# A change to a kernel

A Trainium2 kernel in raw Bass. Each change is traced through the code before it is run; then its result is given, and at the end why.

## The inputs

The reference program's inputs, by name, type and shape:

~~~text
r_dense: float32 [2048, 13]
r_sparse_idx: int32 [2048, 26]
L0_rec_emb_tables: float32 [26, 12500, 64]
L0_rec_dw1: float32 [13, 64]
L0_rec_db1: float32 [64]
L0_rec_dw2: float32 [64, 64]
L0_rec_db2: float32 [64]
L0_rec_ow1: float32 [2079, 512]
L0_rec_ob1: float32 [512]
L0_rec_ow2: float32 [512, 256]
L0_rec_ob2: float32 [256]
L0_rec_ow3: float32 [256, 128]
L0_rec_ob3: float32 [128]
L0_rec_ow4: float32 [128, 1]
L0_rec_ob4: float32 [1]
~~~

## The kernel

This version passes the check below. Parts that the changes do not touch are left out, as marked.

~~~python
from contextlib import ExitStack
import numpy as np
import concourse.bass as bass
from concourse import mybir
F32 = mybir.dt.float32
I32 = mybir.dt.int32
U8 = mybir.dt.uint8
U32 = mybir.dt.uint32
ALU = mybir.AluOpType
ACT = mybir.ActivationFunctionType
P = 128
GROUPS = [(0, 4), (4, 8), (8, 12), (12, 13)]
BATCHES = [(0, 4), (4, 8), (8, 12), (12, 14), (14, 15), (15, 16)]
LAST = BATCHES[-1][0]
SP_OWN = [2, 5, 7, 9, 11, 13, 15]
HELD = 32
ACT_OWN = [6, 10, 14]
ACT_ROWS = 16
OWN = SP_OWN + ACT_OWN
LAST_GROUPS = [(0, 4), (4, 8), (8, 10), (10, 12), (12, 13)]
def kernel_body(
    nc: bass.Bass,
# ... lines 23 to 38 left out
):
    ND, B = dense_t.shape
    D = dw1.shape[1]
    H1, H2, H3 = ow1.shape[1], ow2.shape[1], ow3.shape[1]
    TILES = B // P
    NF = idx.shape[2]
    NP = NF // 2
    SLOTS = NF + 1
    NDELTA = (SLOTS - 1) // 2
    NPAIR = SLOTS * NDELTA
    QUAD = 32
    PC = 3
    PR = ow1_pairs.shape[0] // PC
    M1, M2 = H1 // P, H2 // P
    CHUNK = 512
    RING = 4
    NG = len(GROUPS)
    N = max(b - a for a, b in BATCHES) * P
    SETS = P // QUAD
    HALF = QUAD // 2
    GCOLS = SETS * SLOTS
    assert PR * PC >= NPAIR + 1 and PR <= P and 2 * D == P and H3 == P and H1 == CHUNK and GROUPS[-1][1] == NP
    assert TILES == BATCHES[-1][1] == 16
    with ExitStack() as ctx:
        def sb(name, shape, dt=F32):
            return ctx.enter_context(nc.sbuf_tensor(name, shape, dt))
        def psum(name, shape):
            return ctx.enter_context(nc.psum_tensor(name, shape, F32))
        def sem(name):
            return ctx.enter_context(nc.semaphore(name))
        tr_ps = psum("tr_ps", [P, 2, CHUNK])
# ... lines 70 to 81 left out
        feat = [sb(f"feat{i}", [P, NP, P]) for i in range(2)]
# ... lines 83 to 101 left out
        h1t = [sb(f"h1t{i}", [P, M1, N]) for i in range(2)]
# ... lines 103 to 125 left out
        feat_act = sem("feat_act")
        feat_dve = sem("feat_dve")
        dense_slot = sem("dense_slot")
        slots_act = sem("slots_act")
        slots_dve = sem("slots_dve")
        gram_done = sem("gram_done")
        gram_copied = sem("gram_copied")
# ... lines 133 to 144 left out
        upper_out = sem("upper_out")
# ... lines 146 to 151 left out
        last_l1 = sem("last_l1")
        last_h1 = sem("last_h1")
        last_l2 = sem("last_l2")
        last_h2 = [sem(f"last_h2_{k}") for k in range(M2)]
        last_l3 = sem("last_l3")
        last_h3 = sem("last_h3")
        last_l4 = sem("last_l4")
        last_y = sem("last_y")
        own_in = sem("own_in")
        own_step = sem("own_step")
        own_rows = sem("own_rows")
        fetched = [sem(f"fetched{i}") for i in range(len(OWN))]
        w1_dram = ow1[D:D + NP * P, :].rearrange("(k p) n -> p k n", p=P)
        block = ctx.enter_context(nc.Block())
        def end_stage(t):
            if 4 <= t < 12:
                return divmod(t - 4, 4)
            return {12: (2, 0), 13: (2, 2), 14: (3, 2)}.get(t)
        def mid_stages(t):
            return {13: [(2, 1)], 14: [(2, 3), (3, 0), (3, 1)]}.get(t, [])
        def groups(t):
            return LAST_GROUPS if t == LAST else GROUPS
        def out_count(stage):
            return 4 * stage[0] + stage[1] + 1
        def upper_ps(b, s):
            if b == 3 and s < 2:
                return gram_ps[:, 2 + s, :]
            if b == 4:
                return l1_ps[0][:] if s == 1 else gram_ps[:, 3, :]
            return tr_ps[:, 1, :]
        def last_ps(s):
            return l1_ps[0][:] if s == 1 else tr_ps[:, 0 if s == 2 else 1, :]
        def two_ps(h, part):
            return ((tr_ps[:, 1, :], gram_ps[:, 3, :]), (l1_ps[0][:], tr_ps[:, 0, :]))[h][part]
        def two_move(h, part, q):
            rows_q = slice(q * QUAD, (q + 1) * QUAD)
            n = HALF // 2
            src = two_ps(h, part)[rows_q, 0:n * 2 * SLOTS].rearrange("p (j c g) -> p j c g", c=2, g=SLOTS)[:, :, q - 2, :]
            dst = gram_ps[rows_q, h, part * n * QUAD:(part + 1) * n * QUAD].rearrange(
                "p (j g) -> p j g", g=QUAD)[:, :, 0:SLOTS]
            return dst, src
        def last_turned(c):
            return (tr_ps[0:PR, 0, 0:P], tr_ps[0:PR, 1, 0:P], l1_ps[0][0:PR, 0:P])[c]
        def pair_of(t, k):
            return own[:, OWN.index(t), :] if t in OWN and k == NP - 1 else emb[:, t % RING, k, :]
        def landed(t, n):
            a, b = GROUPS[n]
            return 16 * sum(2 * (b - a) - (n == NG - 1 and s in OWN) for s in range(t % RING, t + 1, RING))
        table_bytes = table.rearrange("r d -> (r d)").bitcast(U8)
        def fetch(eng, engine_type, a, b):
            _, at = nc.values_load_multi_w_load_instructions(
                own_at[0:1, a:b], engines=(engine_type,), min_val=0, max_val=(table.shape[0] - 1) * 4 * D,
                skip_runtime_bounds_check_because="DVE has clamped the rows")
            for r in range(a, b):
                eng.dma_start(own[r % P:r % P + 1, r // P, D:2 * D].bitcast(U8),
                              table_bytes[bass.ds(at[r - a], 4 * D)].rearrange("(o d) -> o d", o=1)
                              ).then_inc(fetched[r // P], 16)
        def upper_cols(b):
            return (BATCHES[b][1] - BATCHES[b][0]) * P
        @block.sync
        def _(sp):
# ... lines 213 to 227 left out
            for b, (a, e) in enumerate(BATCHES):
                if a == LAST:
                    sp.wait_ge(last_y, 1)
                else:
                    sp.wait_ge(upper_out, 4 * b + 4)
                sp.dma_start(out[a * P:e * P, :].rearrange("b o -> o b"), y[:, a * P:e * P]).then_inc(out_stored, 16)
            sp.wait_ge(out_stored, 16 * len(BATCHES))
        @block.gpsimd
        def _(pool):
            for t in range(TILES):
                pool.wait_ge(rows_in, min(t, 1) + 1)
                for n, (a, b) in enumerate(GROUPS):
# ... lines 240 to 249 left out
                    for c in range(2 * a, 2 * b):
# ... lines 251 to 258 left out
                        pool.indirect_dma_start(
                            out=pair_of(t, c // 2)[:, c % 2 * D:(c % 2 + 1) * D], out_offset=None, in_=table,
                            in_offset=bass.IndirectOffsetOnAxis(ap=rows[:, t, c:c + 1], axis=0),
                        ).then_inc(last_gathered[(c // 2 - a) // 2] if t == LAST and n == 2 else gathered[t % RING][n], 16)
        @block.vector
        def _(dve):
            step = 0
            last_row = first_sb[:, 2 * NF:2 * NF + 1].bitcast(F32)
            for a, b in ((0, 1), (1, TILES)):
                if a == 0:
                    dve.wait_ge(first_in, 16)
                    r = first_sb[:, NF:2 * NF].rearrange("p (o c) -> p o c", o=1)
                else:
                    dve.wait_ge(idx_in, 16)
                    r = idx_raw[:, a:b, :]
                w, f = wrap[:, a:b, :], idx_f[:, a:b, :]
                base = first_sb[:, 0:NF].rearrange("p (o c) -> p o c", o=1).to_broadcast([P, b - a, NF])
                nc.vector.tensor_scalar(w, r, 0.0, float(V), ALU.is_lt, ALU.mult).then_inc(idx_step, 1)
                dve.wait_ge(idx_step, step + 1)
                nc.vector.scalar_tensor_tensor(out=f, in0=r, scalar=float(-V), in1=w,
                                               op0=ALU.max, op1=ALU.add).then_inc(idx_step, 1)
                dve.wait_ge(idx_step, step + 2)
                nc.vector.scalar_tensor_tensor(out=rows[:, a:b, :], in0=f, scalar=last_row, in1=base,
                                               op0=ALU.min, op1=ALU.add).then_inc(rows_in, 1)
                step += 2
            for i in range(2):
                nc.vector.memset(slots[i][:, :, :, SLOTS:QUAD], 0.0).then_inc(consts_in, 1)
                nc.vector.memset(pairs_b[i][:, NPAIR:NPAIR + 1], 1.0).then_inc(consts_in, 1)
                nc.vector.memset(pairs_b[i][:, NPAIR + 1:PC * PR], 0.0).then_inc(consts_in, 1)
            dve.wait_ge(own_in, 16)
            w, v_rows = own_f[:], table.shape[0] // NF
            nc.vector.tensor_scalar(w, own_raw[:], 0.0, float(V), ALU.is_lt, ALU.mult).then_inc(own_step, 1)
            dve.wait_ge(own_step, 1)
            nc.vector.scalar_tensor_tensor(out=w, in0=own_raw[:], scalar=float(-V), in1=w,
                                           op0=ALU.max, op1=ALU.add).then_inc(own_step, 1)
            dve.wait_ge(own_step, 2)
            nc.vector.tensor_scalar(w, w, float(V - 1), float((NF - 1) * v_rows), ALU.min, ALU.add).then_inc(own_step, 1)
            dve.wait_ge(own_step, 3)
            nc.vector.tensor_scalar(own_at[:], w, float(4 * D), None, ALU.mult).then_inc(own_rows, 1)
            dve.wait_ge(dense_w_in, 4 * 16)
            def evac_features(t, n):
                a, b = groups(t)[n]
                src = tr_ps[:, n % 2, 0:(b - a) * P].rearrange("p (k c) -> p k c", c=P)
                dve.wait_ge(transposed, t * NG + n + 1)
                nc.vector.tensor_copy(feat[t % 2][:, a:b, :], src).then_inc(feat_dve, 1)
            def group_slots(t, n):
                a, b = groups(t)[n]
                dve.wait_ge(transposed, t * NG + n + 1)
                for half, base in ((0, a), (1, NP + a)):
                    src = tr_ps[half * D:(half + 1) * D, n % 2, 0:(b - a) * P].rearrange(
                        "p (k c h j) -> p h j c k", k=b - a, h=2, j=HALF)
                    for h in range(2):
                        last = nc.vector.tensor_copy(slots[t % 2][h * D:(h + 1) * D, :, :, base:base + b - a], src[:, h])
                last.then_inc(slots_dve, 1)
            def pairs_copy(t):
                dve.wait_ge(pairs_turned, t + 1)
                nc.vector.tensor_copy(pairs[t % 2][:], tr_ps[0:PR, 0, 0:PC * P].rearrange(
                    "p (c b) -> p c b", b=P)).then_inc(pairs_in, 1)
            def hidden1_turn(t):
                dve.wait_ge(h1_turned, t + 1)
                b = sum(t >= e for _, e in BATCHES)
                c = (t - BATCHES[b][0]) * P
                nc.vector.tensor_copy(h1t[b % 2][:, :, c:c + P],
                                      l1_ps[t % 2][:].rearrange("p (m b) -> p m b", b=P)).then_inc(h1t_ready, 1)
            def gram_copies(t, half):
                dve.wait_ge(gram_done, 2 * t + half + 1)
                if half == 0 and t >= 1:
                    dve.wait_ge(gram_turned, t)
                for q in (2, 3):
                    rows_q = slice(q * QUAD, (q + 1) * QUAD)
                    src = gram_ps[rows_q, :, 0:SETS * GCOLS].rearrange(
                        "p (h k) (r c g) -> p h k r c g", h=2, r=SETS, c=SETS)[:, :, :, :, q, :]
                    dst = gram_c[rows_q].rearrange("p (h w k r) g -> p h w k r g", h=2, w=2, k=2)[:, :, half]
                    last = nc.vector.tensor_copy(dst, src)
                last.then_inc(gram_copied, 1)
            def turn_gram(t):
                dve.wait_ge(gram_copied, 4 * t + 4)
                if t >= 2:
                    dve.wait_ge(pairs_picked, t - 1)
                nc.vector.transpose(gram_b[t % 2][:, 0:SLOTS, :],
                                    gram_c[:].rearrange("p i g -> p g i")).then_inc(gram_turned, 1)
            def hidden2(b):
                n = upper_cols(b)
                dve.wait_ge(l2_done, 2 * b + 2)
                nc.vector.tensor_scalar(h2[:, 1, 0:n], upper_ps(b, 1)[:, 0:n], bias_sb[:, OB2 + 1:OB2 + 2], 0.0,
                                        ALU.add, ALU.max).then_inc(upper_out, 1)
            def last_group_slots(n):
                a, b = groups(LAST)[n]
                dve.wait_ge(transposed, LAST * NG + n + 1)
                src = tr_ps[0:D, n % 2, 0:(b - a) * P].rearrange("p (k c h j) -> p h j c k", k=b - a, h=2, j=HALF)
                for h in range(2):
                    last = nc.vector.tensor_copy(slots[LAST % 2][h * D:(h + 1) * D, :, :, a:b], src[:, h])
                last.then_inc(slots_dve, 1)
            def move_twos():
                for part in range(2):
                    dve.wait_ge(last_two, 2 * part + 2)
                    for h in range(2):
                        last = nc.vector.tensor_copy(*two_move(h, part, 3))
                last.then_inc(last_moved, 1)
            def turn_last_gram():
                dve.wait_ge(gram_done, 2 * LAST + 1)
                dve.wait_ge(last_moved, 2)
                src = gram_ps[:, 0:2, :].rearrange("p k (j g) -> p g (k j)", g=QUAD)[:, 0:SLOTS, :]
                nc.vector.transpose(gram_b[LAST % 2][:, 0:SLOTS, :], src).then_inc(gram_turned, 1)
            def pick_high_pairs():
                g = gram_b[LAST % 2]
                dve.wait_ge(gram_turned, LAST + 1)
                nc.vector.tensor_copy(g[:, SLOTS:SLOTS + NDELTA, SLOTS - NDELTA:SLOTS],
                                      g[:, 0:NDELTA, SLOTS - NDELTA:SLOTS]).then_inc(last_ext, 1)
                dve.wait_ge(last_ext, 1)
                flat = g[:].rearrange("p g f -> p (g f)")
                n = NDELTA + 1
                src = bass.AP(tensor=flat.tensor, offset=flat.offset + QUAD + n * (QUAD + 1),
                              ap=[flat.ap[0], [QUAD + 1, SLOTS - n], [QUAD, NDELTA]])
                nc.vector.tensor_copy(pairs_b[LAST % 2][:, n * NDELTA:NPAIR].rearrange("p (s d) -> p s d", d=NDELTA),
                                      src).then_inc(last_high, 1)
            def last_pairs_copy(c):
                dve.wait_ge(pairs_turned, LAST + 1 + c)
                nc.vector.tensor_copy(pairs[LAST % 2][:, c, :], last_turned(c)).then_inc(last_pairs_in[c], 1)
            def last_hidden2():
                dve.wait_ge(last_l2, 2)
                nc.vector.tensor_scalar(h2[:, 1, 0:P], last_ps(1)[:, 0:P], bias_sb[:, OB2 + 1:OB2 + 2], 0.0,
                                        ALU.add, ALU.max).then_inc(last_h2[1], 1)
            for t in range(LAST):
                if t >= 1:
# ... lines 384 to 388 left out
                    pairs_copy(t - 1)
                evac_features(t, 1)
                group_slots(t, 1)
                if t >= 1:
                    hidden1_turn(t - 1)
                for b, s in mid_stages(t):
                    if s == 1:
                        hidden2(b)
                evac_features(t, 3)
                group_slots(t, 3)
            gram_copies(14, 0)
            gram_copies(14, 1)
            turn_gram(14)
            pairs_copy(14)
            evac_features(15, 1)
            group_slots(15, 1)
            hidden1_turn(14)
            hidden2(4)
            evac_features(15, 3)
            group_slots(15, 3)
            last_group_slots(4)
            dve.wait_ge(slots_act, 2 * LAST + 3)
            evac_features(15, 4)
            move_twos()
            turn_last_gram()
            pick_high_pairs()
            last_pairs_copy(0)
            last_pairs_copy(2)
            last_hidden2()
        @block.scalar
        def _(act):
# ... lines 420 to 425 left out
            for c in range(B // CHUNK):
                cols = slice(c * CHUNK, (c + 1) * CHUNK)
                act.wait_ge(dense1_done, c + 1)
                nc.scalar.activation(dense_h[:, cols], gram_ps[0:D, c, :], ACT.Relu,
                                     bias=bias_sb[0:D, DB1:DB1 + 1]).then_inc(dense_h_ready, 1)
            for c in range(B // CHUNK):
# ... lines 432 to 435 left out
            act.wait_ge(dense_e_ready, B // CHUNK)
            def evac_features(t, n):
                a, b = groups(t)[n]
                src = tr_ps[:, n % 2, 0:(b - a) * P].rearrange("p (k c) -> p k c", c=P)
                act.wait_ge(transposed, t * NG + n + 1)
                nc.scalar.copy(feat[t % 2][:, a:b, :], src).then_inc(feat_act, 1)
            def group_slots(t, n):
                a, b = groups(t)[n]
                for half, base in ((0, a), (1, NP + a)):
                    src = tr_ps[half * D:(half + 1) * D, n % 2, 0:(b - a) * P].rearrange(
                        "p (k c h j) -> p h j c k", k=b - a, h=2, j=HALF)
                    for h in range(2):
                        last = nc.scalar.copy(slots[t % 2][h * D:(h + 1) * D, :, :, base:base + b - a], src[:, h])
                last.then_inc(slots_act, 1)
            def gram_copies(t, half):
                act.wait_ge(gram_done, 2 * t + half + 1)
                if half == 0 and t >= 1:
                    act.wait_ge(gram_turned, t)
                for q in (0, 1):
                    rows_q = slice(q * QUAD, (q + 1) * QUAD)
                    src = gram_ps[rows_q, :, 0:SETS * GCOLS].rearrange(
                        "p (h k) (r c g) -> p h k r c g", h=2, r=SETS, c=SETS)[:, :, :, :, q, :]
                    dst = gram_c[rows_q].rearrange("p (h w k r) g -> p h w k r g", h=2, w=2, k=2)[:, :, half]
                    last = nc.scalar.copy(dst, src)
                last.then_inc(gram_copied, 1)
            def pick_pairs(t):
                act.wait_ge(gram_turned, t + 1)
                g = gram_b[t % 2]
                nc.scalar.copy(g[:, SLOTS:SLOTS + NDELTA, SLOTS - NDELTA:SLOTS],
                               g[:, 0:NDELTA, SLOTS - NDELTA:SLOTS]).then_inc(gram_ext, 1)
                act.wait_ge(gram_ext, t + 1)
                flat = g[:].rearrange("p g f -> p (g f)")
                src = bass.AP(tensor=flat.tensor, offset=flat.offset + QUAD,
                              ap=[flat.ap[0], [QUAD + 1, SLOTS], [QUAD, NDELTA]])
                nc.scalar.copy(pairs_b[t % 2][:, 0:NPAIR].rearrange("p (s d) -> p s d", d=NDELTA), src).then_inc(
                    pairs_picked, 1)
            def hidden1(t):
                act.wait_ge(l1_done, t + 1)
                nc.scalar.activation(h1[t % 2][:], l1_ps[t % 2][:], ACT.Relu).then_inc(h1_ready, 1)
            def hidden2(b):
                n = upper_cols(b)
                act.wait_ge(l2_done, 2 * b + 1)
                nc.scalar.activation(h2[:, 0, 0:n], upper_ps(b, 0)[:, 0:n], ACT.Relu,
                                     bias=bias_sb[:, OB2:OB2 + 1]).then_inc(upper_out, 1)
            def hidden3(b):
                n = upper_cols(b)
                act.wait_ge(l3_done, b + 1)
                nc.scalar.activation(h3[:, 0:n], upper_ps(b, 2)[:, 0:n], ACT.Relu,
                                     bias=bias_sb[:, OB3:OB3 + 1]).then_inc(upper_out, 1)
            def result(b):
                n, c = upper_cols(b), BATCHES[b][0] * P
                act.wait_ge(l4_done, b + 1)
                nc.scalar.activation(y[0:1, c:c + n], upper_ps(b, 3)[0:1, 0:n], ACT.Identity,
                                     bias=bias_sb[0:1, OB4:OB4 + 1]).then_inc(upper_out, 1)
            def dense_slots(t):
                src = dense_e[:, t * P:(t + 1) * P].rearrange("p (c h j) -> p h j c", h=2, j=HALF)
                for h in range(2):
                    last = nc.scalar.copy(slots[t % 2][h * D:(h + 1) * D, :, :, NF], src[:, h])
                last.then_inc(dense_slot, 1)
            def upper_act(b, s):
                if s == 0:
                    hidden2(b)
                elif s == 2:
                    hidden3(b)
                elif s == 3:
                    result(b)
            def last_group_slots(n):
                a, b = groups(LAST)[n]
                act.wait_ge(transposed, LAST * NG + n + 1)
                src = tr_ps[D:2 * D, n % 2, 0:(b - a) * P].rearrange("p (k c h j) -> p h j c k", k=b - a, h=2, j=HALF)
                for h in range(2):
                    last = nc.scalar.copy(slots[LAST % 2][h * D:(h + 1) * D, :, :, NP + a:NP + b], src[:, h])
                last.then_inc(slots_act, 1)
            def move_twos():
                for part in range(2):
                    act.wait_ge(last_two, 2 * part + 2)
                    for h in range(2):
                        last = nc.scalar.copy(*two_move(h, part, 2))
                last.then_inc(last_moved, 1)
            def pick_low_pairs():
                act.wait_ge(gram_turned, LAST + 1)
                flat = gram_b[LAST % 2][:].rearrange("p g f -> p (g f)")
                n = NDELTA + 1
                src = bass.AP(tensor=flat.tensor, offset=flat.offset + QUAD,
                              ap=[flat.ap[0], [QUAD + 1, n], [QUAD, NDELTA]])
                nc.scalar.copy(pairs_b[LAST % 2][:, 0:n * NDELTA].rearrange("p (s d) -> p s d", d=NDELTA),
                               src).then_inc(last_low, 1)
            def last_pairs_copy(c):
                act.wait_ge(pairs_turned, LAST + 1 + c)
                nc.scalar.copy(pairs[LAST % 2][:, c, :], last_turned(c)).then_inc(last_pairs_in[c], 1)
            def last_hidden1(part):
                m = slice(2 * part, 2 * part + 2)
                act.wait_ge(last_l1, part + 1)
                src = (l1_ps[LAST % 2][:, 0:2 * P], gram_ps[:, 2, 0:2 * P])[part].rearrange("p (m b) -> p m b", b=P)
                nc.scalar.activation(h1t[1][:, m, 0:P], src, ACT.Relu).then_inc(last_h1, 1)
            def last_hidden2():
                act.wait_ge(last_l2, 1)
                nc.scalar.activation(h2[:, 0, 0:P], last_ps(0)[:, 0:P], ACT.Relu,
                                     bias=bias_sb[:, OB2:OB2 + 1]).then_inc(last_h2[0], 1)
            def fetch_some(i):
                a, b = (min(x * ACT_ROWS, len(ACT_OWN) * P) for x in (i, i + 1))
                if i == 0:
                    act.wait_ge(own_rows, 1)
                if a < b:
                    fetch(act, mybir.EngineType.Activation, len(SP_OWN) * P + a, len(SP_OWN) * P + b)
            def last_hidden3():
                act.wait_ge(last_l3, 1)
                nc.scalar.activation(h3[:, 0:P], last_ps(2)[:, 0:P], ACT.Relu,
                                     bias=bias_sb[:, OB3:OB3 + 1]).then_inc(last_h3, 1)
            def last_result():
                act.wait_ge(last_l4, 1)
                nc.scalar.activation(y[0:1, LAST * P:B], last_ps(3)[0:1, 0:P], ACT.Identity,
                                     bias=bias_sb[0:1, OB4:OB4 + 1]).then_inc(last_y, 1)
            for t in range(LAST):
                if t >= 1:
                    gram_copies(t - 1, 0)
                    if end_stage(t - 1):
                        upper_act(*end_stage(t - 1))
                evac_features(t, 0)
                group_slots(t, 0)
                if t >= 1:
                    gram_copies(t - 1, 1)
                    pick_pairs(t - 1)
                    hidden1(t - 1)
                dense_slots(t)
                for stage in mid_stages(t):
                    upper_act(*stage)
                fetch_some(2 * t)
                evac_features(t, 2)
                group_slots(t, 2)
                fetch_some(2 * t + 1)
            gram_copies(14, 0)
            hidden3(3)
            gram_copies(14, 1)
            result(3)
            evac_features(15, 0)
            group_slots(15, 0)
            pick_pairs(14)
            hidden1(14)
            dense_slots(15)
            hidden2(4)
            evac_features(15, 2)
            group_slots(15, 2)
            hidden3(4)
            result(4)
            last_group_slots(4)
            move_twos()
            pick_low_pairs()
            last_pairs_copy(1)
            last_hidden1(0)
            last_hidden1(1)
            last_hidden2()
            last_hidden3()
            last_result()
        @block.tensor
        def _(pe):
# ... lines 592 to 601 left out
            pe.wait_ge(dense_e_ready, B // CHUNK)
            def transposes(t, n):
                a, b = GROUPS[n]
                if n >= 2:
                    pe.wait_ge((slots_act, slots_dve)[n % 2], 2 * t + 1)
                if n == 1 and t >= 1 and end_stage(t - 1):
                    pe.wait_ge(upper_out, out_count(end_stage(t - 1)))
                if n == 2 and t >= 1:
                    pe.wait_ge(pairs_in, t)
                if n == 3 and mid_stages(t):
                    pe.wait_ge(upper_out, out_count(mid_stages(t)[0]))
                pe.wait_ge(gathered[t % RING][n], landed(t, n))
                if t in OWN and n == NG - 1:
                    pe.wait_ge(fetched[OWN.index(t)], 16 * P)
                for k in range(a, b):
                    last = nc.tensor.transpose(tr_ps[:, n % 2, (k - a) * P:(k - a + 1) * P], pair_of(t, k),
                                               ident_sb[:])
                last.then_inc(transposed, 1)
            def last_transposes(n):
                a, b = LAST_GROUPS[n]
                if n in (2, 3):
                    pe.wait_ge(last_gathered[n - 2], 32 * (b - a))
                else:
                    pe.wait_ge(gathered[LAST % RING][3], landed(LAST, NG - 1))
                    if LAST in OWN:
                        pe.wait_ge(fetched[OWN.index(LAST)], 16 * P)
                for k in range(a, b):
                    last = nc.tensor.transpose(tr_ps[:, n % 2, (k - a) * P:(k - a + 1) * P], pair_of(LAST, k),
                                               ident_sb[:])
                last.then_inc(transposed, 1)
            def turn_pairs(t, evacuated):
                pe.wait_ge(slots_act, evacuated)
                pe.wait_ge(pairs_picked, t + 1)
                for c in range(PC):
                    mm = nc.tensor.transpose(tr_ps[0:PR, 0, c * P:(c + 1) * P],
                                             pairs_b[t % 2][:, c * PR:(c + 1) * PR], ident_sb[:])
                mm.then_inc(pairs_turned, 1)
            def gram(t, half):
                if half == 0:
                    pe.wait_ge(dense_slot, t + 1)
                    pe.wait_ge(slots_act, 2 * t + 2)
                    pe.wait_ge(slots_dve, 2 * t + 2)
                    if t == 14:
                        pe.wait_ge(upper_out, out_count((3, 1)))
                if 2 * t + half > 0:
                    pe.wait_ge(gram_copied, 4 * t + 2 * half)
                for j in range(half * HALF // 2, (half + 1) * HALF // 2):
                    for h in range(2):
                        x = slots[t % 2][h * D:(h + 1) * D, j]
                        bank, r = 2 * h + j // SETS % 2, j % SETS
                        mm = nc.tensor.matmul(gram_ps[:, bank, r * GCOLS:(r + 1) * GCOLS],
                                              x.rearrange("p c f -> p (c f)"), x[:, :, 0:SLOTS],
                                              start=True, stop=True)
                mm.then_inc(gram_done, 1)
            def features1(t, a, b):
                for n in range(a, b):
# ... lines 658 to 664 left out
                    else:
                        if n in (1, 9):
                            pe.wait_ge(feat_act, 2 * t + 1 + n // 9)
                        if n in (5, 13):
                            pe.wait_ge(feat_dve, 2 * t + 1 + n // 13)
                        if t == 0 and n % 4 == 1:
                            pe.wait_ge(w1_in[n // 4], 16)
                        nc.tensor.matmul(l1_ps[t % 2][:], feat[t % 2][:, n - 1, :], w1_sb[:, n - 1, :],
                                         start=False, stop=False)
            def pairs1(t):
                if t == 0:
                    pe.wait_ge(w1p_in, 16)
                pe.wait_ge(pairs_in, t + 1)
                for c in range(PC):
                    mm = nc.tensor.matmul(l1_ps[t % 2][:], pairs[t % 2][:, c, :], w1p_sb[:, c, :],
                                          start=False, stop=c == PC - 1)
                mm.then_inc(l1_done, 1)
            def turn_hidden1(t):
                pe.wait_ge(h1_ready, t + 1)
                for m in range(M1):
                    mm = nc.tensor.transpose(l1_ps[t % 2][:, m * P:(m + 1) * P], h1[t % 2][:, m * P:(m + 1) * P],
                                             ident_sb[:])
                mm.then_inc(h1_turned, 1)
            def upper(b, s, evacuated):
                n = upper_cols(b)
                pe.wait_ge(slots_dve, evacuated)
                if b + s > 0 and (b, s) not in ((3, 1), (4, 1)):
                    pe.wait_ge(upper_out, 4 * b + s)
                if (b, s) == (3, 0):
                    pe.wait_ge(gram_copied, 4 * 13 + 4)
                if s == 0:
                    pe.wait_ge(h1t_ready, BATCHES[b][1])
                    if b == 0:
                        pe.wait_ge(w234_in, 48)
                if s in (0, 1):
                    for k in range(M1):
                        mm = nc.tensor.matmul(upper_ps(b, s)[:, 0:n], w2_sb[:, k, s * P:(s + 1) * P], h1t[b % 2][:, k, 0:n],
                                              start=(k == 0), stop=(k == M1 - 1))
                    mm.then_inc(l2_done, 1)
                elif s == 2:
                    for k in range(M2):
                        mm = nc.tensor.matmul(upper_ps(b, s)[:, 0:n], w3_sb[:, k, :], h2[:, k, 0:n],
                                              start=(k == 0), stop=(k == M2 - 1))
                    mm.then_inc(l3_done, 1)
                else:
                    nc.tensor.matmul(upper_ps(b, s)[0:1, 0:n], w4_sb[:], h3[:, 0:n], start=True, stop=True).then_inc(l4_done, 1)
            def last_gram():
                pe.wait_ge(slots_act, 2 * LAST + 3)
                pe.wait_ge(slots_dve, 2 * LAST + 3)
                n = HALF // 2
                for part in range(2):
                    if part == 0:
                        pe.wait_ge(feat_dve, 2 * LAST + 2)
                    else:
                        pe.wait_ge(feat_dve, 2 * LAST + 3)
                        pe.wait_ge(upper_out, out_count((4, 3)))
                    for j in range(n):
                        for h in range(2):
                            x = slots[LAST % 2][h * D:(h + 1) * D, part * n + j, 2:4]
                            mm = nc.tensor.matmul(two_ps(h, part)[2 * QUAD:P, j * 2 * SLOTS:(j + 1) * 2 * SLOTS],
                                                  x.rearrange("p c f -> p (c f)"), x[:, :, 0:SLOTS],
                                                  start=True, stop=True)
                            if j == n - 1:
                                mm.then_inc(last_two, 1)
                for j in range(HALF):
                    for c in range(2):
                        for h in range(2):
                            x = slots[LAST % 2][h * D:(h + 1) * D, j, c]
                            mm = nc.tensor.matmul(gram_ps[c * QUAD:(c + 1) * QUAD, h, j * QUAD:j * QUAD + SLOTS],
                                                  x, x[:, 0:SLOTS], start=True, stop=True)
                mm.then_inc(gram_done, 1)
            def turn_last_pairs():
                pe.wait_ge(feat_dve, 2 * LAST + 3)
                pe.wait_ge(last_low, 1)
                for c in range(PC):
                    if c == 1:
                        pe.wait_ge(last_high, 1)
                    nc.tensor.transpose(last_turned(c), pairs_b[LAST % 2][:, c * PR:(c + 1) * PR],
                                        ident_sb[:]).then_inc(pairs_turned, 1)
            def last_l1_ps(m):
                return (l1_ps[LAST % 2][:], gram_ps[:, 2, :])[m // 2][:, m % 2 * P:(m % 2 + 1) * P]
            def last_features1(a, b, parts=range(M1)):
                for n in range(a, b):
                    if n == 0:
                        pe.wait_ge(h1t_ready, LAST - 1)
                        pe.wait_ge(gram_copied, 4 * LAST)
                        w, x = w1d_sb[:], dense_e[:, LAST * P:B]
                    else:
                        if n in (1, 9):
                            pe.wait_ge(feat_act, 2 * LAST + 1 + n // 9)
                        if n in (5, 11, 13):
                            pe.wait_ge(feat_dve, 2 * LAST + 1 + n // 11 + n // 13)
                        w, x = w1_sb[:, n - 1, :], feat[LAST % 2][:, n - 1, :]
                    for m in parts:
                        nc.tensor.matmul(last_l1_ps(m), w[:, m * P:(m + 1) * P], x,
                                         start=(n == 0 and m % 2 == 0), stop=False)
            def last_pairs1():
                for c in range(PC):
                    pe.wait_ge(last_pairs_in[c], 1)
                    for m in range(M1):
                        mm = nc.tensor.matmul(last_l1_ps(m), w1p_sb[:, c, m * P:(m + 1) * P],
                                              pairs[LAST % 2][:, c, :], start=False, stop=c == PC - 1 and m % 2 == 1)
                        if c == PC - 1 and m % 2 == 1:
                            mm.then_inc(last_l1, 1)
            def last_layer2():
                for part in range(2):
                    pe.wait_ge(last_h1, part + 1)
                    for s in range(M2):
                        for k in (2 * part, 2 * part + 1):
                            mm = nc.tensor.matmul(last_ps(s)[:, 0:P], w2_sb[:, k, s * P:(s + 1) * P],
                                                  h1t[1][:, k, 0:P], start=(k == 0), stop=(k == M1 - 1))
                        if part == 1:
                            mm.then_inc(last_l2, 1)
            def last_layer3():
                for k in range(M2):
                    pe.wait_ge(last_h2[k], 1)
                    mm = nc.tensor.matmul(last_ps(2)[:, 0:P], w3_sb[:, k, :], h2[:, k, 0:P],
                                          start=(k == 0), stop=(k == M2 - 1))
                mm.then_inc(last_l3, 1)
            def last_layer4():
                pe.wait_ge(last_h3, 1)
                nc.tensor.matmul(last_ps(3)[0:1, 0:P], w4_sb[:], h3[:, 0:P], start=True, stop=True).then_inc(last_l4, 1)
            for t in range(LAST):
# ... lines 788 to 797 left out
                features1(t, 5, 9)
                for stage in mid_stages(t):
                    upper(*stage, 2 * t + 1)
                transposes(t, 2)
                transposes(t, 3)
                features1(t, 9, 14)
                gram(t, 0)
                if end_stage(t):
                    upper(*end_stage(t), 2 * t + 2)
            gram(14, 1)
            upper(3, 3, 30)
            transposes(15, 0)
            last_features1(0, 5)
            turn_pairs(14, 31)
            pairs1(14)
            pe.wait_ge(upper_out, 16)
            transposes(15, 1)
            turn_hidden1(14)
            last_features1(5, 9)
            upper(4, 0, 31)
            upper(4, 1, 31)
            pe.wait_ge(pairs_in, 15)
            last_transposes(2)
            last_features1(9, 11)
            pe.wait_ge(dense_slot, LAST + 1)
            pe.wait_ge(slots_act, 2 * LAST + 2)
            last_transposes(3)
            upper(4, 2, 31)
            last_features1(11, 12)
            upper(4, 3, 31)
            last_transposes(4)
            last_features1(12, 13, (0, 1))
            last_gram()
            last_features1(12, 13, (2, 3))
            last_features1(13, 14)
            turn_last_pairs()
            last_pairs1()
            last_layer2()
            last_layer3()
            last_layer4()
def pair_rows(slots, deltas, emb_of_slot):
    n = len(emb_of_slot)
    number = {}
    for f in range(n):
        for g in range(f + 1, n):
            number[f, g] = len(number)
    order = []
    for s in range(slots):
        for d in range(1, deltas + 1):
            f, g = emb_of_slot[s], emb_of_slot[(s + d) % slots]
            order.append(number[min(f, g), max(f, g)])
    return order
def kernel(**inputs):
    import numpy as _np
# ... lines 852 to 855 left out
    NF, V, D = x["emb_tables"].shape
    B = x["r_dense"].shape[0]
    NP, SLOTS = NF // 2, NF + 1
# ... lines 859 to 871 left out
    base = _np.tile(_np.arange(NF, dtype=_np.int32) * (V + P - 1), (P, 1))
# ... lines 873 to 891 left out
    args = [nc.dram_tensor(k, a.shape, _mybir.dt.from_np(a.dtype), kind="ExternalInput").ap()
            for k, a in arrays.items()]
    args.append(nc.dram_tensor("out_dram", (B, 1), F32, kind="ExternalOutput").ap())
# ... lines 895 to 898 left out
~~~

## The check

Each version is built for the chip and then run in the instruction-level simulator with its race detector on. The run must end, and the outputs must be finite and agree with the reference within bounds. A version can fail by a data race, a semaphore race, a deadlock, NaN or inf, wrong values, a read of memory that it has not written, or a refusal by the build. The simulator fills memory that was never written with NaN and refuses most reads of bytes that still belong to an earlier tile. The race detector takes semaphore waits and drains, with what follows from them, as order. Queue order serves between TensorE's matmuls and transposes, except in the row-tile case below; on another engine it does not order a compute instruction's write after an earlier compute instruction's read, whatever the distance. It also counts as data races, when nothing orders them, two engines on one PSUM bank and 32-partition quadrant, reads included; two matmuls from different row tiles of one tiling mode into one bank and quadrant; and two Pool instructions in which different Q7 cores both read or both write the same 16 partitions, the cores being counted from each operand's start partition. A wait on an engine's compute instruction covers its earlier compute instructions. Most reads of SBUF or PSUM bytes last written under another tensor's name are refused, padding included.

## Change 1, to the kernel above

~~~diff
--- before.py
+++ after.py
@@ -10,7 +10,7 @@
 ACT = mybir.ActivationFunctionType
 P = 128
 GROUPS = [(0, 4), (4, 8), (8, 12), (12, 13)]
-BATCHES = [(0, 4), (4, 8), (8, 12), (12, 14), (14, 15), (15, 16)]
+BATCHES = [(0, 4), (4, 8), (8, 11), (11, 13), (13, 14), (14, 15), (15, 16)]
 LAST = BATCHES[-1][0]
 SP_OWN = [2, 5, 7, 9, 11, 13, 15]
 HELD = 32
@@ -164,19 +164,20 @@
         w1_dram = ow1[D:D + NP * P, :].rearrange("(k p) n -> p k n", p=P)
         block = ctx.enter_context(nc.Block())
         def end_stage(t):
-            if 4 <= t < 12:
-                return divmod(t - 4, 4)
-            return {12: (2, 0), 13: (2, 2), 14: (3, 2)}.get(t)
+            if 4 <= t < 8:
+                return 0, t - 4
+            return {8: (1, 0), 9: (1, 1), 10: (1, 3), 11: (2, 1), 12: (2, 3), 13: (3, 2), 14: (4, 2)}.get(t)
         def mid_stages(t):
-            return {13: [(2, 1)], 14: [(2, 3), (3, 0), (3, 1)]}.get(t, [])
+            return {10: [(1, 2)], 11: [(2, 0)], 12: [(2, 2)], 13: [(3, 0), (3, 1)],
+                    14: [(3, 3), (4, 0), (4, 1)]}.get(t, [])
         def groups(t):
             return LAST_GROUPS if t == LAST else GROUPS
         def out_count(stage):
             return 4 * stage[0] + stage[1] + 1
         def upper_ps(b, s):
-            if b == 3 and s < 2:
+            if b in (3, 4) and s < 2:
                 return gram_ps[:, 2 + s, :]
-            if b == 4:
+            if b == 5:
                 return l1_ps[0][:] if s == 1 else gram_ps[:, 3, :]
             return tr_ps[:, 1, :]
         def last_ps(s):
@@ -349,6 +350,10 @@
                 for h in range(2):
                     last = nc.vector.tensor_copy(slots[LAST % 2][h * D:(h + 1) * D, :, :, a:b], src[:, h])
                 last.then_inc(slots_dve, 1)
+            def evac_half(n):
+                a, b = LAST_GROUPS[n]
+                src = tr_ps[0:D, n % 2, 0:(b - a) * P].rearrange("p (k c) -> p k c", c=P)
+                nc.vector.tensor_copy(feat[LAST % 2][0:D, a:b, :], src).then_inc(feat_dve, 1)
             def move_twos():
                 for part in range(2):
                     dve.wait_ge(last_two, 2 * part + 2)
@@ -403,11 +408,11 @@
             evac_features(15, 1)
             group_slots(15, 1)
             hidden1_turn(14)
-            hidden2(4)
-            evac_features(15, 3)
-            group_slots(15, 3)
+            hidden2(5)
+            last_group_slots(3)
+            evac_half(3)
             last_group_slots(4)
-            dve.wait_ge(slots_act, 2 * LAST + 3)
+            dve.wait_ge(slots_act, 2 * LAST + 4)
             evac_features(15, 4)
             move_twos()
             turn_last_gram()
@@ -506,6 +511,10 @@
                 for h in range(2):
                     last = nc.scalar.copy(slots[LAST % 2][h * D:(h + 1) * D, :, :, NP + a:NP + b], src[:, h])
                 last.then_inc(slots_act, 1)
+            def evac_half(n):
+                a, b = LAST_GROUPS[n]
+                src = tr_ps[D:P, n % 2, 0:(b - a) * P].rearrange("p (k c) -> p k c", c=P)
+                nc.scalar.copy(feat[LAST % 2][D:P, a:b, :], src).then_inc(feat_act, 1)
             def move_twos():
                 for part in range(2):
                     act.wait_ge(last_two, 2 * part + 2)
@@ -527,7 +536,7 @@
                 m = slice(2 * part, 2 * part + 2)
                 act.wait_ge(last_l1, part + 1)
                 src = (l1_ps[LAST % 2][:, 0:2 * P], gram_ps[:, 2, 0:2 * P])[part].rearrange("p (m b) -> p m b", b=P)
-                nc.scalar.activation(h1t[1][:, m, 0:P], src, ACT.Relu).then_inc(last_h1, 1)
+                nc.scalar.activation(h1t[0][:, m, 0:P], src, ACT.Relu).then_inc(last_h1, 1)
             def last_hidden2():
                 act.wait_ge(last_l2, 1)
                 nc.scalar.activation(h2[:, 0, 0:P], last_ps(0)[:, 0:P], ACT.Relu,
@@ -565,20 +574,22 @@
                 group_slots(t, 2)
                 fetch_some(2 * t + 1)
             gram_copies(14, 0)
-            hidden3(3)
+            hidden3(4)
             gram_copies(14, 1)
-            result(3)
+            result(4)
             evac_features(15, 0)
             group_slots(15, 0)
             pick_pairs(14)
             hidden1(14)
             dense_slots(15)
-            hidden2(4)
+            hidden2(5)
             evac_features(15, 2)
             group_slots(15, 2)
-            hidden3(4)
-            result(4)
+            hidden3(5)
+            last_group_slots(3)
+            evac_half(3)
             last_group_slots(4)
+            result(5)
             move_twos()
             pick_low_pairs()
             last_pairs_copy(1)
@@ -608,7 +619,7 @@
                     pe.wait_ge(upper_out, out_count(end_stage(t - 1)))
                 if n == 2 and t >= 1:
                     pe.wait_ge(pairs_in, t)
-                if n == 3 and mid_stages(t):
+                if n == 3 and mid_stages(t) and t != 13:
                     pe.wait_ge(upper_out, out_count(mid_stages(t)[0]))
                 pe.wait_ge(gathered[t % RING][n], landed(t, n))
                 if t in OWN and n == NG - 1:
@@ -641,8 +652,8 @@
                     pe.wait_ge(dense_slot, t + 1)
                     pe.wait_ge(slots_act, 2 * t + 2)
                     pe.wait_ge(slots_dve, 2 * t + 2)
-                    if t == 14:
-                        pe.wait_ge(upper_out, out_count((3, 1)))
+                    if t in (13, 14):
+                        pe.wait_ge(upper_out, out_count((t - 10, 1)))
                 if 2 * t + half > 0:
                     pe.wait_ge(gram_copied, 4 * t + 2 * half)
                 for j in range(half * HALF // 2, (half + 1) * HALF // 2):
@@ -688,10 +699,10 @@
             def upper(b, s, evacuated):
                 n = upper_cols(b)
                 pe.wait_ge(slots_dve, evacuated)
-                if b + s > 0 and (b, s) not in ((3, 1), (4, 1)):
+                if b + s > 0 and (b, s) not in ((3, 1), (4, 1), (5, 1)):
                     pe.wait_ge(upper_out, 4 * b + s)
-                if (b, s) == (3, 0):
-                    pe.wait_ge(gram_copied, 4 * 13 + 4)
+                if (b, s) in ((3, 0), (4, 0)):
+                    pe.wait_ge(gram_copied, 4 * (b + 9) + 4)
                 if s == 0:
                     pe.wait_ge(h1t_ready, BATCHES[b][1])
                     if b == 0:
@@ -709,15 +720,16 @@
                 else:
                     nc.tensor.matmul(upper_ps(b, s)[0:1, 0:n], w4_sb[:], h3[:, 0:n], start=True, stop=True).then_inc(l4_done, 1)
             def last_gram():
-                pe.wait_ge(slots_act, 2 * LAST + 3)
+                pe.wait_ge(slots_act, 2 * LAST + 4)
                 pe.wait_ge(slots_dve, 2 * LAST + 3)
                 n = HALF // 2
                 for part in range(2):
                     if part == 0:
+                        pe.wait_ge(feat_act, 2 * LAST + 3)
                         pe.wait_ge(feat_dve, 2 * LAST + 2)
                     else:
                         pe.wait_ge(feat_dve, 2 * LAST + 3)
-                        pe.wait_ge(upper_out, out_count((4, 3)))
+                        pe.wait_ge(upper_out, out_count((5, 3)))
                     for j in range(n):
                         for h in range(2):
                             x = slots[LAST % 2][h * D:(h + 1) * D, part * n + j, 2:4]
@@ -750,8 +762,8 @@
                         pe.wait_ge(gram_copied, 4 * LAST)
                         w, x = w1d_sb[:], dense_e[:, LAST * P:B]
                     else:
-                        if n in (1, 9):
-                            pe.wait_ge(feat_act, 2 * LAST + 1 + n // 9)
+                        if n in (1, 9, 11):
+                            pe.wait_ge(feat_act, 2 * LAST + 1 + n // 9 + n // 11)
                         if n in (5, 11, 13):
                             pe.wait_ge(feat_dve, 2 * LAST + 1 + n // 11 + n // 13)
                         w, x = w1_sb[:, n - 1, :], feat[LAST % 2][:, n - 1, :]
@@ -772,7 +784,7 @@
                     for s in range(M2):
                         for k in (2 * part, 2 * part + 1):
                             mm = nc.tensor.matmul(last_ps(s)[:, 0:P], w2_sb[:, k, s * P:(s + 1) * P],
-                                                  h1t[1][:, k, 0:P], start=(k == 0), stop=(k == M1 - 1))
+                                                  h1t[0][:, k, 0:P], start=(k == 0), stop=(k == M1 - 1))
                         if part == 1:
                             mm.then_inc(last_l2, 1)
             def last_layer3():
@@ -805,31 +817,31 @@
                 if end_stage(t):
                     upper(*end_stage(t), 2 * t + 2)
             gram(14, 1)
-            upper(3, 3, 30)
+            upper(4, 3, 30)
             transposes(15, 0)
             last_features1(0, 5)
             turn_pairs(14, 31)
             pairs1(14)
-            pe.wait_ge(upper_out, 16)
+            pe.wait_ge(upper_out, 20)
             transposes(15, 1)
             turn_hidden1(14)
             last_features1(5, 9)
-            upper(4, 0, 31)
-            upper(4, 1, 31)
+            upper(5, 0, 31)
+            upper(5, 1, 31)
             pe.wait_ge(pairs_in, 15)
             last_transposes(2)
-            last_features1(9, 11)
+            upper(5, 2, 31)
+            last_features1(9, 10)
+            last_transposes(3)
+            last_features1(10, 11)
             pe.wait_ge(dense_slot, LAST + 1)
             pe.wait_ge(slots_act, 2 * LAST + 2)
-            last_transposes(3)
-            upper(4, 2, 31)
-            last_features1(11, 12)
-            upper(4, 3, 31)
             last_transposes(4)
-            last_features1(12, 13, (0, 1))
+            upper(5, 3, 31)
+            last_features1(11, 12, (0, 1))
             last_gram()
-            last_features1(12, 13, (2, 3))
-            last_features1(13, 14)
+            last_features1(11, 12, (2, 3))
+            last_features1(12, 14)
             turn_last_pairs()
             last_pairs1()
             last_layer2()
~~~

### Trace

1. Hunks in order.
   - `BATCHES`: seven batches, ending (8,11),(11,13),(13,14),(14,15),(15,16). `LAST` stays 15 and `N` stays 512.
   - `end_stage`/`mid_stages`: new schedule of upper stages.
   - `upper_ps`: batches 3 and 4 use `gram_ps` banks 2 and 3 for s<2. Batch 5 takes the old batch 4 places.
   - DVE: `evac_half`; tail group 3 becomes `last_group_slots(3)`, `evac_half(3)`; slots_act wait raised to 34.
   - ACT: `evac_half`; `last_hidden1` writes `h1t[0]`; tail reordered, with `result(5)` after `last_group_slots(4)`.
   - PE: `transposes` n==3 wait skipped at t=13; `gram` waits at t=13 and 14; `upper` waits; `last_gram` counts; n==11 feat_act wait; `last_layer2` reads `h1t[0]`; tail reordered.

2. Stage order on PE: (0,0)-(0,3) at t=4..7, (1,0) at 8, (1,1) at 9, then 10: (1,2),(1,3); 11: (2,0),(2,1); 12: (2,2),(2,3); 13: (3,0),(3,1),(3,2); 14: (3,3),(4,0),(4,1),(4,2); tail (4,3),(5,0)..(5,3). Each stage occurs once. ACT follows the same order, mid stages inside its iteration and end stages at the top of the next. `hidden2` on DVE for mid stages (3,1) and (4,1) comes from its s==1 test. End stages (0,1), (1,1) and (2,1) need the DVE call in the five omitted lines 384 to 388. They cannot be seen, and no fault is drawn from them.

3. Are inputs ready? `upper` s==0 waits `h1t_ready` for `BATCHES[b][1]`: 8 at t=8, 11 at t=11, 13 at t=13, 14 at t=14, 15 in the tail. `hidden1_turn(t-1)` on DVE in iteration t gives 11, 13 and 14 before that iteration's `hidden2`. No cycle arises on the DVE side. The PE turn lies in omitted lines 788 to 797; the old (3,0) at t=14 had the same need of tile 13.

4. Is `h1t` overwritten early? Tile 8 writes `h1t[0]` after (0,1) at t=5. Tile 11 writes `h1t[1]` in iteration 12, after (1,1) at t=9. Tile 13 writes `h1t[0]` in iteration 14, after (2,1) at t=11. Tile 14 writes `h1t[1]` after (3,1). Each write waits `h1_turned`, whose increment is on a PE transpose later than those reads. The Trainium skill's TensorE page states that MATMULs complete in program order. `last_hidden1` writes `h1t[0]` after `last_l1`, later than (4,1), and `last_layer2` reads `h1t[0]`: names agree.

5. Can upper_out be met by the wrong increment? (3,0) on ACT gives 13 and (3,1) on DVE gives 14, in either order, but only 14 is waited on: `gram(13,0)` waits `out_count((3,1))`=14 and `upper(3,2)` waits 14. The exclusion `t != 13` removes exactly the ambiguous 13. At t=14, `transposes(14,3)` waits 16, already required by `upper(4,0)` before (4,1) is issued, so 16 is (3,3). `gram(14,0)` and `upper(4,2)` wait 18; `upper(5,2)` waits 22. SP waits 4b+4, all whole batches. No ambiguous level remains.

6. `gram_ps` banks 2 and 3. `upper(3,0)` waits gram_copied 4*12+4=52, which is tile 12's four copies; `upper(4,0)` waits 56, tile 13's. (4,0) also waits upper_out 16, so batch 3's readers are finished. `gram(13,0)` and `gram(14,0)` wait 14 and 18 before overwriting. `upper(5,0)` on bank 3 follows gram_copied 60 in `last_features1` n==0.

7. `tr_ps` bank 1. Mid stages wait slots_dve 2t+1, so group 1 is evacuated. (1,2), (2,0), (2,2) and (3,3) are released to group 3 by 7, 9, 11 and 16. At t=13 the mid stages use gram banks, so dropping the n==3 wait loses nothing for bank 1; slots_dve 27 remains. `transposes(t,1)` waits 8, 10, 12, 15 for end stages at t=10..13, and 20 precedes `transposes(15,1)`.

8. Buffers `h2`, `h3`, `y`. `hidden2(b)` overwrites `h2` after an l2_done increment later than `upper(b-1,2)`; `hidden3(b)` follows `upper(b-1,3)` likewise. `y` columns come from `BATCHES`, disjoint, and SP stores seven and waits 112.

9. Tail counts.
   - slots_act: 30, then 31 (15,0), 32 (15,2), 33 and 34 from last groups 3 and 4. `last_gram` waits 34.
   - slots_dve: 31, 32, 33; waited 33.
   - feat_act: 31, 32, 33 (`evac_half`); n==11 waits 31+1+1=33.
   - feat_dve: 31, 32 (`evac_half`), 33 (group 4); n==11 waits 32, n==13 waits 31+1+1=33.
   - transposed: 64 for group 3, 65 for group 4, in issue order.

10. Tail banks. `last_transposes(3)` writes bank 1 after `upper(5,...,31)` waited slots_dve 31; group 1 was its last occupant. `last_transposes(4)` writes bank 0 after slots_act 32, past both ACT reads of group 2. For group 3, DVE reads partitions 0:64 and ACT 64:128: disjoint quadrants, for `last_group_slots` and `evac_half` alike. Does `evac_half` lack a wait? It stands after `last_group_slots(3)`, which waits transposed 64 on the same engine. That also covers the old readers of `feat[1]` (tile 13). The two halves together fill `feat[1][:,10:12]`, and n=11 waits on both. Both are copies PSUM to SBUF, starts 0 and 64 matched; legal.

11. DVE `evac_features(15,4)` reads all 128 partitions of bank 0. ACT's read of its upper half ends before slots_act 34, which DVE waits for. ACT then goes to gram bank 3 in `result(5)` and to bank 1 and `l1_ps[0]` in `move_twos` part 0; bank 0 comes only with part 1.

12. `last_gram` part 0 writes bank 1 and `l1_ps[0]`. feat_act 33 and feat_dve 32 close both readers of bank 1; upper_out 22 (from `upper(5,2)`) closes DVE's read of `l1_ps[0]`. Part 1 writes gram bank 3 after upper_out 24 (`result(5)`) and bank 0 after feat_dve 33. Bank 3's own chain 22, 23, 24 separates (5,2), (5,3) and their readers.

13. Tail deadlock? PE: (5,2), transposes 3, transposes 4, (5,3), n=11, `last_gram`. ACT: `hidden2(5)`, group 2, `hidden3(5)`, last 3, last 4, `result(5)`, moves. Transposes 4 needs only slots_act 32, (5,3) needs 23, n=11 needs 33 of feat_act; each producer stands before whatever waits on later PE work. DVE needs slots_act 34 before feat_dve 33, and that comes from ACT ahead of `result(5)`. The waits run forward.

14. Feature coverage of the last tile: 0-4, 5-8, 9, 10, 11 with parts (0,1) then (2,3), then 12 and 13. Every index gets all four parts once, and `start` remains at n==0 only. `last_features1` writes `l1_ps[1]` and gram bank 2, touched by no tail reader until `last_l1`.

15. No fault is found. The riskiest new access is the split evacuation of bank 1 followed by `last_gram` part 0, closed by `pe.wait_ge(feat_act, 2 * LAST + 3)` with the feat_dve wait. The remaining doubt is the omitted DVE handling of end stage (2,1) in lines 384 to 388. The forecast is a pass.

Verdict before the run: it passes the check (chance of passing: 88 in 100).

### Result

The version passed the check. It also gave the right result on a Trainium2 chip.

## Why change 1 passed

A near version failed with a data race:

~~~text
PsumBankConflict: PSUM bank conflict (core 0): Activation READ(tr_ps) and the earlier DVE READ(tr_ps) both use PSUM bank 1, partitions 0-31, and nothing orders them: the earlier instruction is DVE instruction #284 and engine Activation is only synchronized with DVE instructions through #282.
Prior Instruction I-4618 : DVE TensorCopy out=[dt.float32@slots1_set+131082:[[2048, 64], [32, 64], [1, 2]]] in=[dt.float32@tr_ps_set+528:[[1024, 64], [1, 16], [32, 4], [128, 2]]] 
Current Instruction I-6301 : ACT TensorCopy wait:S[transposed]>=64 out=[dt.float32@feat1_set+1280:[[1664, 128], [1, 256]]] in=[dt.float32@tr_ps_set+512:[[1024, 128], [1, 256]]]  update:S[feat_act]++1
~~~

From that version to this one (the hunks that bear on the fault; 3 others are left out):

~~~diff
--- before.py
+++ after.py
@@ -351,4 +351,8 @@
                     last = nc.vector.tensor_copy(slots[LAST % 2][h * D:(h + 1) * D, :, :, a:b], src[:, h])
                 last.then_inc(slots_dve, 1)
+            def evac_half(n):
+                a, b = LAST_GROUPS[n]
+                src = tr_ps[0:D, n % 2, 0:(b - a) * P].rearrange("p (k c) -> p k c", c=P)
+                nc.vector.tensor_copy(feat[LAST % 2][0:D, a:b, :], src).then_inc(feat_dve, 1)
             def move_twos():
                 for part in range(2):
@@ -406,7 +410,8 @@
             hidden1_turn(14)
             hidden2(5)
-            group_slots(15, 3)
+            last_group_slots(3)
+            evac_half(3)
             last_group_slots(4)
-            dve.wait_ge(slots_act, 2 * LAST + 3)
+            dve.wait_ge(slots_act, 2 * LAST + 4)
             evac_features(15, 4)
             move_twos()
@@ -507,4 +512,8 @@
                     last = nc.scalar.copy(slots[LAST % 2][h * D:(h + 1) * D, :, :, NP + a:NP + b], src[:, h])
                 last.then_inc(slots_act, 1)
+            def evac_half(n):
+                a, b = LAST_GROUPS[n]
+                src = tr_ps[D:P, n % 2, 0:(b - a) * P].rearrange("p (k c) -> p k c", c=P)
+                nc.scalar.copy(feat[LAST % 2][D:P, a:b, :], src).then_inc(feat_act, 1)
             def move_twos():
                 for part in range(2):
@@ -578,5 +587,6 @@
             group_slots(15, 2)
             hidden3(5)
-            evac_features(15, 3)
+            last_group_slots(3)
+            evac_half(3)
             last_group_slots(4)
             result(5)
@@ -717,6 +727,7 @@
                     if part == 0:
                         pe.wait_ge(feat_act, 2 * LAST + 3)
+                        pe.wait_ge(feat_dve, 2 * LAST + 2)
                     else:
-                        pe.wait_ge(feat_dve, 2 * LAST + 2)
+                        pe.wait_ge(feat_dve, 2 * LAST + 3)
                         pe.wait_ge(upper_out, out_count((5, 3)))
                     for j in range(n):
@@ -754,6 +765,6 @@
                         if n in (1, 9, 11):
                             pe.wait_ge(feat_act, 2 * LAST + 1 + n // 9 + n // 11)
-                        if n in (5, 13):
-                            pe.wait_ge(feat_dve, 2 * LAST + 1 + n // 13)
+                        if n in (5, 11, 13):
+                            pe.wait_ge(feat_dve, 2 * LAST + 1 + n // 11 + n // 13)
                         w, x = w1_sb[:, n - 1, :], feat[LAST % 2][:, n - 1, :]
                     for m in parts:
~~~

The delicate place is transposed group 3 of tile 15, in `tr_ps` bank 1, which DVE and ACT both evacuate at once. The rule is the checker's, and the Trainium skill's PSUM page agrees: two engines may not use one bank and 32-partition quadrant at the same time, reads included.

In the near version DVE ran `group_slots(15, 3)`, whose first half reads partitions 0 to 63, and ACT ran `evac_features(15, 3)`, which reads all 128. The message shows that pair: the DVE copy at `tr_ps_set+528` over 64 partitions against the ACT copy at `tr_ps_set+512` over 128. ACT had waited `transposed` 64, but was synchronized with DVE only through #282, not #284.

Now `last_group_slots(3)` and `evac_half(3)` run on both engines. DVE reads `tr_ps[0:D, ...]` and ACT reads `tr_ps[D:2 * D, ...]` and `tr_ps[D:P, ...]`, with D = 64. The quadrants are disjoint, so no order is needed between the readers.

The split gives `feat[1][:, 10:12]` two writers. The n = 11 waits cover both: `feat_act` 33 and `feat_dve` 32. The same two counts stand before `last_gram` part 0 overwrites bank 1.

The trace in hindsight. The forecast was right. Step 10 decided it: the two engines read partitions 0:64 and 64:128 of bank 1, which is exactly what the near version lacked. Step 12 closes the later overwrite. Step 15 names that overwrite's `feat_act` wait as the closing line; the near fault itself is closed by the partition split.

Step 13 is false in "Transposes 4 needs only slots_act 32": the printed code also waits for `dense_slot` 16, `gathered[3][3]` and `fetched` 16 * 128 = 2048. The `dense_slot` wait makes no cycle, since `dense_slots(15)` stands earlier on ACT.

Steps 2, 3 and 15 left the omitted DVE and PE lines open; the pass settles that they serve the new schedule.

To carry over. When evacuation of one PSUM bank is shared between two engines, list each copy's 32-partition quadrants, reads included, and then check that every consumer and the next overwrite are ordered after both engines' copies, by semaphore waits or drains and what follows from them.
